# A change to a kernel

A Trainium2 kernel in raw Bass. Each change is traced through the code before it is run; then its result is given, and at the end why.

## The inputs

The reference program's inputs, by name, type and shape:

~~~text
x: float32 [12500, 64]
src: int32 [412500]
dst: int32 [412500]
edge_attr_32: float32 [412500, 32]
L0_gnn_W1: float32 [96, 128]
L0_gnn_b1: float32 [128]
L0_gnn_W2: float32 [128, 64]
L0_gnn_b2: float32 [64]
L0_gnn_W3: float32 [128, 128]
L0_gnn_b3: float32 [128]
L0_gnn_W4: float32 [128, 64]
L0_gnn_b4: float32 [64]
~~~

## The kernel

This version passes the check below. Parts that the changes do not touch are left out, as marked.

~~~python
from contextlib import ExitStack
import concourse.bass as bass
from concourse import mybir
F32 = mybir.dt.float32
BF16 = mybir.dt.bfloat16
I32 = mybir.dt.int32
ALU = mybir.AluOpType
ACT = mybir.ActivationFunctionType
AX = mybir.AxisListType
P = 128
N_NODES, F_X, F_E, HID, F_OUT = 12500, 64, 32, 128, 64
N_EDGES = 412500
EPS = 1e-5
TPG = 4
GROUP = TPG * P
GROUPS = -(-N_EDGES // GROUP)
BODY = 13
TURNS = GROUPS // BODY
PARTS = ((0, 7), (7, BODY))
WINDOW = 64
NODE_TILES = -(-N_NODES // P)
PAIRS = NODE_TILES // 2
PAIR = 2 * P
NODES_PAD = NODE_TILES * P
CHUNKS = 7
# ... lines 26 to 35 stand in the diff
    ctx = ExitStack()
    with ctx:
        def sb(name, shape, dt=F32):
            return ctx.enter_context(nc.sbuf_tensor(name, shape, dt))
        def pb(name, shape):
            return ctx.enter_context(nc.psum_tensor(name, shape, F32))
        def sem(name):
            return ctx.enter_context(nc.semaphore(name))
        agg = sb("agg", [P, 2, NODES_PAD + WINDOW])
        hT = sb("hT", [P, PAIRS, P])
        dst_rel = sb("dst_rel", [P, GROUPS * TPG])
        dst_int = dst_rel[:, :].bitcast(I32)
        base_i = sb("base_i", [1, GROUPS], I32)
        base_f = sb("base_f", [1, GROUPS])
        limit = sb("limit", [1, GROUPS])
        gat = sb("gat", [P, BODY, GROUP])
# ... lines 52 to 63 stand in the diff
        b2row = sb("b2row", [P, F_OUT])
        w3x = sb("w3x", [P, 2, HID])
        w3a = sb("w3a", [F_OUT, HID])
        w4s = sb("w4s", [P, F_OUT])
        b1b = sb("b1b", [P, HID])
        b4b = sb("b4b", [P, F_OUT])
# ... lines 70 to 75 stand in the diff
        iotaf = sb("iotaf", [P, WINDOW])
        viol = sb("viol", [P, 3])
        vsum = sb("vsum", [1, 1])
        flag = sb("flag", [1, 1], I32)
# ... lines 80 to 107 stand in the diff
        pad_zeroed = sem("pad_zeroed")
        pool_consts = sem("pool_consts")
        dve_consts = sem("dve_consts")
        iota_up = sem("iota_up")
        base_copied = sem("base_copied")
        base_spread = sem("base_spread")
        rel_ready = sem("rel_ready")
        limit_ready = sem("limit_ready")
        low_checked = sem("low_checked")
        all_checked = sem("all_checked")
# ... lines 118 to 124 stand in the diff
        ln_var = sem("ln_var")
        ln_std = sem("ln_std")
        ln_rstd = sem("ln_rstd")
        ln_scaled = sem("ln_scaled")
        h_turned = sem("h_turned")
# ... lines 130 to 137 stand in the diff
        gathered = [sem(f"gathered{s}") for s in range(BODY)]
        edge_mm = sem("edge_mm")
        summed = sem("summed")
        relued = sem("relued")
# ... lines 142 to 148 stand in the diff
        averaged = sem("averaged")
        w3_mm = sem("w3_mm")
        g_relued = sem("g_relued")
        w4_mm = sem("w4_mm")
        y_biased = sem("y_biased")
        y_ready = sem("y_ready")
        y_out = sem("y_out")
        gen_in = sem("gen_in")
        gen_gathered = sem("gen_gathered")
        gen_edge_mm = sem("gen_edge_mm")
        gen_dst_f = sem("gen_dst_f")
        gen_summed = sem("gen_summed")
        gen_relued = sem("gen_relued")
        gen_iota_up = sem("gen_iota_up")
        gen_selected = sem("gen_selected")
        gen_stepped = sem("gen_stepped")
        gen_mm = sem("gen_mm")
        gen_acc = sem("gen_acc")
        def done(i, s):
            return i * BODY + (BODY + s + 1)
        def user_before(s, bufs):
# ... lines 170 to 175 stand in the diff
            eng.wait_ge(flag_ready, 1)
            taken = eng.value_load(flag[0:1, 0:1])
            with eng.If(taken == 0):
                fast()
            with eng.Else():
                general()
# ... lines 182 to 193 stand in the diff
                             src_t[:, bass.ds(i * (BODY * TPG) + lo * TPG, (hi - lo) * TPG)])\
                  .then_inc(idx_in[h], 16)
# ... lines 196 to 211 stand in the diff
            sp.dma_start(b3c[:, :], b3.rearrange("(h a) -> h a", a=1)).then_inc(weights_in, 16)
            sp.wait_ge(pad_zeroed, 1)
# ... lines 214 to 233 stand in the diff
                    for h, (lo, hi) in enumerate(PARTS):
                        if pair is not None and h == 1:
                            node_store(pair)
                        for s in range(lo, hi):
                            sp.wait_ge(gathered[s], i * (16 * TPG) + 16 * TPG)
                        settle(sp)
                        sp.wait_ge(edge_mm, done(i, hi - 1))
                        load_part(i + 1, h)
                        if pair is not None and h == 0:
                            node_load(pair)
                with sp.Fori(0, LAG) as i:
# ... lines 245 to 254 stand in the diff
                    sp.dma_start(gen_dst_i, dst_t[:, bass.ds(k * TPG, TPG)]).then_inc(gen_in, 16)
                    sp.dma_start(edg[:, 0, :], edge_t[:, bass.ds(k * P, P)]).then_inc(gen_in, 16)
                with sp.Fori(0, PAIRS) as c:
                    node_load(c)
                    node_store(c)
# ... lines 260 to 268 stand in the diff
            pool.memset(b2row[:, :], 0.0).then_inc(pad_zeroed, 1)
            pool.memset(ident[:, :], 0.0).then_inc(pool_consts, 1)
            pool.iota(iotaf[:, :], [[1, WINDOW]], base=0, channel_multiplier=0,
                      allow_small_or_imprecise_dtypes=True).then_inc(pool_consts, 1)
            pool.iota(limit[:, :], [[PAIR, TURNS], [0, BODY]], base=-PAIR * (LAG - 1), channel_multiplier=0,
                      allow_small_or_imprecise_dtypes=True).then_inc(pool_consts, 1)
# ... lines 275 to 297 stand in the diff
                            if s == lo:
                                pool.wait_ge(idx_in[h], i * 16 + 16)
                        pool.wait_ge(window_mm, done(i, s - BODY))
                        settle(pool)
# ... lines 302 to 307 stand in the diff
                    pool.wait_ge(gen_in, k * 48 + 48)
                    settle(pool)
                    for j in range(TPG):
                        gather(0, j, gen_gathered)
# ... lines 312 to 329 stand in the diff
                   .then_inc(bias_in, 16)
            act.dma_start(b1b[:, :], b1.partition_broadcast(P)).then_inc(bias_in, 16)
# ... lines 332 to 362 stand in the diff
            act.wait_ge(weights_in, 16 * 12)
            def fast():
                def turn(i, pair):
                    for s in range(BODY):
                        act.wait_ge(summed, done(i, s))
                        nc.scalar.activation(gat[:, s, :], gat[:, s, :], ACT.Relu).then_inc(relued, 1)
                        if pair is not None and s == 5:
                            node_relu(pair)
                with act.Fori(0, LAG) as i:
                    turn(i, None)
                with act.Fori(0, EARLY_PAIRS) as c:
                    turn(c + LAG, c)
                for c in range(EARLY_PAIRS, PAIRS):
                    node_relu(c)
            def general():
                with act.Fori(0, GROUPS) as k:
                    act.wait_ge(gen_summed, k + 1)
                    nc.scalar.activation(gat[:, 0, :], gat[:, 0, :], ACT.Relu).then_inc(gen_relued, 1)
                with act.Fori(0, PAIRS) as c:
                    node_relu(c)
# ... lines 383 to 389 stand in the diff
                                      base_f[0:1, h * (GROUPS // 2):(h + 1) * (GROUPS // 2)],
                                      start=True, stop=True)
# ... lines 392 to 420 stand in the diff
                                        start=True, stop=True)
            def node_w2(c):
                cols = bass.ds(c * PAIR, PAIR)
                nc.tensor.matmul(s2_ps, w2s[:, :], agg[:, 0, cols], start=True, stop=False)
                nc.tensor.matmul(s2_ps, b2row[:, :], agg[:, 1, cols], start=False, stop=True).then_inc(w2_mm, 1)
            def node_w3(c):
                pe.wait_ge(averaged, c + 1)
                nc.tensor.matmul(g_ps, w3a[:, :], mean[:, :], start=True, stop=False)
                for q in range(2):
                    mm = nc.tensor.matmul(g_ps[:, q * P:(q + 1) * P], w3x[:, q, :],
                                          hT[:, bass.ds(c, 1), :].rearrange("p a n -> p (a n)"),
                                          start=False, stop=(q == 1))
                mm.then_inc(w3_mm, 1)
            def node_w4(c):
                pe.wait_ge(g_relued, c + 1)
                for q in range(2):
                    mm = nc.tensor.matmul(o_ps[:, q * F_OUT:(q + 1) * F_OUT], gact[:, q * P:(q + 1) * P],
                                          w4s[:, :], start=True, stop=True)
                mm.then_inc(w4_mm, 1)
            def fast():
                def window_sums(i, s):
                    pe.wait_ge(relued, done(i, s))
                    pe.wait_ge(selected, done(i, s))
                    pe.wait_ge(accumulated, done(i, user_before(s, 2)))
                    for j in range(TPG):
                        nc.tensor.matmul(wps[:, s % 2, 0:WINDOW], gat[:, s, j * P:(j + 1) * P], sel[:, s % 2, j, :],
                                         start=(j == 0), stop=(j == TPG - 1))
                    for j in range(TPG):
                        mm = nc.tensor.matmul(wps[:, s % 2, WINDOW:2 * WINDOW], onesb[:, :],
                                              sel[:, s % 2, j, :].bitcast(BF16)[:, 1::2],
                                              start=(j == 0), stop=(j == TPG - 1))
                    mm.then_inc(window_mm, 1)
                def turn(i, pair):
                    for s in range(BODY):
                        for h, (lo, hi) in enumerate(PARTS):
                            if s == lo:
                                pe.wait_ge(edg_in[h], i * 16 + 16)
# ... lines 458 to 461 left out
                        if pair is not None and s == 2:
                            pe.wait_ge(accumulated, done(i, -1))
                            node_w2(pair)
                        if pair is not None and s == 4:
                            node_w3(pair)
                        if pair is not None and s == 6:
                            node_w4(pair)
                    window_sums(i, BODY - 1)
                with pe.Fori(0, LAG) as i:
                    turn(i, None)
                with pe.Fori(0, EARLY_PAIRS) as c:
                    turn(c + LAG, c)
                pe.wait_ge(accumulated, done(TURNS, -1))
                for c in range(EARLY_PAIRS, PAIRS):
                    node_w2(c)
                    node_w3(c)
                    node_w4(c)
            def general():
                with pe.Fori(0, GROUPS) as k:
                    pe.wait_ge(gen_in, k * 48 + 48)
                    edge_products(0, 0).then_inc(gen_edge_mm, 1)
                    pe.wait_ge(gen_relued, k + 1)
                    settle(pe)
                    with pe.Fori(0, PAIRS) as b:
                        pe.wait_ge(gen_selected, k * PAIRS + b + 1)
                        for j in range(TPG):
                            nc.tensor.matmul(gen_ps[:, 0, :], gat[:, 0, j * P:(j + 1) * P], gen_sel[:, j, :],
                                             start=(j == 0), stop=(j == TPG - 1))
                        for j in range(TPG):
                            mm = nc.tensor.matmul(gen_ps[:, 1, :], onesb[:, :],
                                                  gen_sel[:, j, :].bitcast(BF16)[:, 1::2],
                                                  start=(j == 0), stop=(j == TPG - 1))
                        mm.then_inc(gen_mm, 1)
                pe.wait_ge(gen_acc, (GROUPS + 1) * PAIRS)
                with pe.Fori(0, PAIRS) as c:
                    node_w2(c)
                    node_w3(c)
                    node_w4(c)
# ... lines 500 to 505 stand in the diff
            nc.vector.memset(onesf[:, :], 1.0).then_inc(dve_consts, 1)
# ... lines 507 to 522 stand in the diff
                                               scalar=-1.0 / F_X, in1=v, op0=ALU.mult, op1=ALU.add)\
# ... lines 524 to 545 stand in the diff
                nc.vector.tensor_tensor(
                    dst_rel[:, half].rearrange("p (g j) -> p g j", j=TPG),
                    dst_int[:, half].rearrange("p (g j) -> p g j", j=TPG),
# ... lines 549 to 579 stand in the diff
                  .then_inc(cnt_clamped, 1)
                dve.wait_ge(cnt_clamped, c + 1)
                nc.vector.reciprocal(rcnt[:, :], rcnt[:, :]).then_inc(cnt_inverted, 1)
            def node_mean(c):
# ... lines 584 to 598 stand in the diff
                    rel = dst_rel[:, bass.ds(i * (BODY * TPG) + s * TPG, TPG)]
                    nc.vector.tensor_tensor(sel[:, s % 2, :, :],
                                            iota_ps.unsqueeze(1).to_broadcast([P, TPG, WINDOW]),
                                            rel.unsqueeze(2).to_broadcast([P, TPG, WINDOW]), ALU.is_equal)\
                      .then_inc(selected, 1)
                def add_sources(i, s):
                    dve.wait_ge(edge_mm, done(i, s))
                    dve.wait_ge(gathered[s], i * (16 * TPG) + 16 * TPG)
                    nc.vector.tensor_tensor(gat[:, s, :], mps[:, s % 2, :], gat[:, s, :], ALU.add).then_inc(summed, 1)
                def accumulate(i, s):
                    base = dve.value_load(base_i[0:1, bass.ds(i * BODY + s, 1)], min_val=0, max_val=NODES_PAD)
                    dve.wait_ge(window_mm, done(i, s))
                    dve.wait_ge(accumulated, done(i, s - 1))
                    window = agg[:, :, bass.ds(base, WINDOW)]
                    nc.vector.tensor_tensor(window,
                                            wps[:, s % 2, 0:2 * WINDOW].rearrange("p (c w) -> p c w", c=2),
                                            window, ALU.add).then_inc(accumulated, 1)
                def turn(i, pair):
                    for s in range(BODY):
                        select(i, s)
                        add_sources(i, s)
                        if s >= 1:
                            accumulate(i, s - 1)
                        if pair is not None and s == 1:
                            node_counts(pair)
                        if pair is not None and s == 3:
                            node_mean(pair)
                        if pair is not None and s == 7:
                            node_result(pair)
                    accumulate(i, BODY - 1)
                with dve.Fori(0, LAG) as i:
                    turn(i, None)
                with dve.Fori(0, EARLY_PAIRS) as c:
                    turn(c + LAG, c)
                dve.wait_ge(accumulated, done(TURNS, -1))
# ... lines 634 to 640 stand in the diff
                    dve.wait_ge(gen_in, k * 48 + 48)
                    nc.vector.tensor_copy(gen_dst, gen_dst_i).then_inc(gen_dst_f, 1)
                    dve.wait_ge(gen_edge_mm, k + 1)
                    dve.wait_ge(gen_gathered, k * (16 * TPG) + 16 * TPG)
                    nc.vector.tensor_tensor(gat[:, 0, :], mps[:, 0, :], gat[:, 0, :], ALU.add).then_inc(gen_summed, 1)
                    dve.wait_ge(gen_dst_f, k + 1)
# ... lines 647 to 658 stand in the diff
                with dve.Fori(0, PAIRS) as c:
                    node_counts(c)
                    node_mean(c)
                    node_result(c)
            path(dve, fast, general)
def kernel(x, src, dst, edge_attr_32, L0_gnn_W1, L0_gnn_b1, L0_gnn_W2, L0_gnn_b2, L0_gnn_W3, L0_gnn_b3,
           L0_gnn_W4, L0_gnn_b4):
    import numpy as np
    import concourse.bacc as bacc
    from concourse.bass_utils import run_bass_kernel_spmd
    x_pad = np.zeros((NODES_PAD, F_X), np.float32)
    x_pad[:N_NODES] = np.asarray(x)
    src_pad = np.zeros(GROUPS * GROUP, np.int32)
    src_pad[:N_EDGES] = np.asarray(src)
    dst_pad = np.full(GROUPS * GROUP, N_NODES, np.int32)
    dst_pad[:N_EDGES] = np.asarray(dst)
    edge_pad = np.zeros((GROUPS * GROUP, F_E), np.float32)
    edge_pad[:N_EDGES] = np.asarray(edge_attr_32)
    arrays = {
        "x_t": x_pad.reshape(NODE_TILES, P, F_X).transpose(1, 0, 2).reshape(P, NODE_TILES * F_X),
        "src_t": src_pad.reshape(GROUPS * TPG, P).T,
        "dst_t": dst_pad.reshape(GROUPS * TPG, P).T,
        "edge_t": edge_pad.reshape(GROUPS, TPG, P, F_E).transpose(1, 3, 0, 2).reshape(TPG * F_E, GROUPS * P),
        "w1": L0_gnn_W1, "b1": L0_gnn_b1, "w2": L0_gnn_W2, "b2": L0_gnn_b2,
        "w3": L0_gnn_W3, "b3": L0_gnn_b3, "w4": L0_gnn_W4, "b4": L0_gnn_b4,
    }
    arrays = {f"in_{name}": np.ascontiguousarray(a) for name, a in arrays.items()}
    nc = bacc.Bacc("TRN2", target_bir_lowering=False, num_devices=1)
    args = [nc.dram_tensor(name, a.shape, mybir.dt.from_np(a.dtype), kind="ExternalInput").ap()
            for name, a in arrays.items()]
    y = nc.dram_tensor("out_y", (P, NODE_TILES * F_OUT), F32, kind="ExternalOutput").ap()
    gnn_layer(nc, *args, y)
    r = run_bass_kernel_spmd(nc, [arrays], core_ids=[0])
    y_np = np.asarray(r.results[0]["out_y"])
    return np.ascontiguousarray(y_np.reshape(P, NODE_TILES, F_OUT).transpose(1, 0, 2).reshape(NODES_PAD, F_OUT)[:N_NODES])
~~~

## The check

Each version is built for the chip and then run in the instruction-level simulator with its race detector on. The run must end, and the outputs must be finite and agree with the reference within bounds. A version can fail by a data race, a semaphore race, a deadlock, NaN or inf, wrong values, a read of memory that it has not written, or a refusal by the build. The simulator fills memory that was never written with NaN and refuses most reads of bytes that still belong to an earlier tile. The race detector takes semaphore waits and drains, with what follows from them, as order. Queue order serves between TensorE's matmuls and transposes, except in the row-tile case below; on another engine it does not order a compute instruction's write after an earlier compute instruction's read, whatever the distance. It also counts as data races, when nothing orders them, two engines on one PSUM bank and 32-partition quadrant, reads included; two matmuls from different row tiles of one tiling mode into one bank and quadrant; and two Pool instructions in which different Q7 cores both read or both write the same 16 partitions, the cores being counted from each operand's start partition. A wait on an engine's compute instruction covers its earlier compute instructions. Most reads of SBUF or PSUM bytes last written under another tensor's name are refused, padding included.

## Change 1, to the kernel above

~~~diff
--- before.py
+++ after.py
@@ -26,10 +26,14 @@
 CPAIRS = PAIRS // CHUNKS
 CTILES = 2 * CPAIRS
 CCOLS = CTILES * F_X
-LAG = 15
+X_BUFS = 3
+PIECES = ((0, 2), (2, 4), (4, 6), (6, 7))
+TURNED = ((0, 4), (4, 7))
+HALVES = ((0, 8), (8, 14))
+LAG = 14
 EARLY_PAIRS = TURNS - LAG
 assert GROUPS == TURNS * BODY and NODE_TILES == 2 * PAIRS and PAIRS == CHUNKS * CPAIRS
-assert CHUNKS % 2 == 1
+assert PIECES[-1][1] == TURNED[-1][1] == CPAIRS and HALVES[-1][1] == CTILES
 def gnn_layer(nc, x_t, src_t, dst_t, edge_t, w1, b1, w2, b2, w3, b3, w4, b4, y_t):
     proj = nc.dram_tensor("projected_nodes", [NODES_PAD, HID], F32, kind="Internal").ap()
     proj_tiles = proj.rearrange("(i p) h -> p i h", p=P)
@@ -52,12 +56,11 @@
         edg = sb("edg", [P, BODY, P])
         idx = sb("idx", [P, BODY * TPG], I32)
         sel = sb("sel", [P, 2, TPG, WINDOW])
-        xin = sb("xin", [P, 2, CCOLS])
         sq = sb("sq", [P, CCOLS])
         lnsum = sb("lnsum", [P, CTILES])
         lnvar = sb("lnvar", [P, CTILES])
         lnstd = sb("lnstd", [P, CTILES])
-        lnrstd = sb("lnrstd", [P, CTILES])
+        lnrstd = sb("lnrstd", [P, 2, CTILES])
         w1x = sb("w1x", [P, 2 * HID])
         w1e = sb("w1e", [P, TPG, HID])
         w2s = sb("w2s", [P, F_OUT])
@@ -70,6 +73,7 @@
         b3c = sb("b3c", [P, 1])
         epsc = sb("epsc", [P, 1])
         windc = sb("windc", [P, 1])
+        zero = sb("zero", [P, 1])
         ident = sb("ident", [P, P])
         onesf = sb("onesf", [P, P])
         onesb = sb("onesb", [P, P], BF16)
@@ -80,28 +84,28 @@
         rcnt = sb("rcnt", [F_OUT, PAIR])
         mean = sb("mean", [F_OUT, PAIR])
         gact = sb("gact", [P, PAIR])
-        xpair = sb("xpair", [P, 2 * F_X])
+        xpair = sb("xpair", [P, 2, 2 * F_X])
         ypair = sb("ypair", [P, 2 * F_OUT])
         slots = gat[:, :, :].rearrange("p s n -> p (s n)")
         pout = slots[:, 0:2 * CTILES * HID].rearrange("p (b i h) -> p b i h", b=2, h=HID)
-        trash = slots[:, 2 * CTILES * HID:2 * CTILES * HID + GROUPS * TPG // 2].bitcast(BF16)
+        xin = slots[:, 2 * CTILES * HID:2 * CTILES * HID + X_BUFS * CCOLS].rearrange("p (b n) -> p b n", b=X_BUFS)
+        trash = edg[:, :, :].rearrange("p g e -> p (g e)").bitcast(BF16)[:, 0:GROUPS * TPG]
         gen_iota = slots[:, 1 * GROUP:1 * GROUP + PAIR]
         gen_sel = slots[:, 2 * GROUP:4 * GROUP].rearrange("p (j w) -> p j w", j=TPG)
         gen_dst = slots[:, 4 * GROUP:4 * GROUP + TPG]
         gen_dst_i = slots[:, 5 * GROUP:5 * GROUP + TPG].bitcast(I32)
-        mps = pb("mps", [P, 2, GROUP])
-        wps = pb("wps", [P, 2, 512])
-        ips = pb("ips", [P, 512])
-        nps = pb("nps", [P, 3, 512])
-        iota_ps = ips[:, 0:WINDOW]
-        s2_ps = nps[0:F_OUT, 0, 0:PAIR]
-        g_ps = nps[:, 1, 0:PAIR]
-        o_ps = nps[:, 2, 0:2 * F_OUT]
-        tps = mps[:, :, :].rearrange("p b (q n) -> p b q n", q=4)
-        ups = wps
-        base_ps = nps[:, 0:2, 0:GROUPS // 2]
-        viol_ps = nps[0:1, 2, 0:3]
-        gen_ps = wps[:, 0, :].rearrange("p (c n) -> p c n", c=2)
+        banks = pb("banks", [P, 8, 512])
+        mps = banks[:, 0:2, :]
+        wps = banks[:, 2:4, :]
+        iota_ps = banks[:, 4, 0:WINDOW]
+        s2_ps = banks[0:F_OUT, 5, 0:PAIR]
+        g_ps = banks[:, 6, 0:PAIR]
+        o_ps = banks[:, 7, 0:2 * F_OUT]
+        tps = banks[:, 0:2, :].rearrange("p b (q n) -> p b q n", n=P)
+        ups = [banks[:, k, :] for k in (2, 3, 5, 6)]
+        base_ps = banks[:, 5:7, 0:GROUPS // 2]
+        viol_ps = banks[0:1, 7, 0:3]
+        gen_ps = banks[:, 2, :].rearrange("p (c n) -> p c n", c=2)
         weights_in = sem("weights_in")
         bias_in = sem("bias_in")
         dst_in = sem("dst_in")
@@ -118,7 +122,7 @@
         viol_summed = sem("viol_summed")
         vsum_ready = sem("vsum_ready")
         flag_ready = sem("flag_ready")
-        x_in = [sem(f"x_in{b}") for b in range(2)]
+        x_in = [sem(f"x_in{b}") for b in range(X_BUFS)]
         ln_sum = sem("ln_sum")
         ln_centred = sem("ln_centred")
         ln_squared = sem("ln_squared")
@@ -130,8 +134,9 @@
         h_kept = sem("h_kept")
         projected = sem("projected")
         biased = sem("biased")
-        proj_out = [sem(f"proj_out{b}") for b in range(2)]
-        agg_zeroed = sem("agg_zeroed")
+        proj_out = [[sem(f"proj_out{b}{half}") for half in range(2)] for b in range(2)]
+        agg_zeroed_pool = sem("agg_zeroed_pool")
+        agg_zeroed_act = sem("agg_zeroed_act")
         settled = sem("settled")
         idx_in = [sem(f"idx_in{h}") for h in range(2)]
         edg_in = [sem(f"edg_in{h}") for h in range(2)]
@@ -142,7 +147,7 @@
         selected = sem("selected")
         window_mm = sem("window_mm")
         accumulated = sem("accumulated")
-        xpair_in = sem("xpair_in")
+        xpair_in = [sem(f"xpair_in{b}") for b in range(2)]
         cnt_clamped = sem("cnt_clamped")
         cnt_inverted = sem("cnt_inverted")
         w2_mm = sem("w2_mm")
@@ -170,6 +175,16 @@
             if s >= bufs:
                 return s - bufs
             return max(q for q in range(BODY) if q % bufs == s % bufs) - BODY
+        def table_written(eng):
+            for b in range(2):
+                for half in range(2):
+                    eng.wait_ge(proj_out[b][half], 16 * ((CHUNKS + 1 - b) // 2))
+        agg_flat = agg[:, :, :].rearrange("p c n -> p (c n)")
+        clear = agg_flat.shape[1] // (2 * CHUNKS)
+        assert clear * 2 * CHUNKS <= agg_flat.shape[1] < (clear + 1) * 2 * CHUNKS
+        def cleared(part):
+            lo = part * clear
+            return agg_flat[:, lo:lo + clear] if part < 2 * CHUNKS - 1 else agg_flat[:, lo:]
         def settle(eng):
             eng.sem_inc(settled, 1)
         def path(eng, fast, general):
@@ -182,12 +197,16 @@
         block = ctx.enter_context(nc.Block())
         @block.sync
         def _(sp):
-            def load_x(c, b):
-                sp.dma_start(xin[:, b, :], x_t[:, bass.ds(c * CCOLS, CCOLS)]).then_inc(x_in[b], 16)
-            def store_proj(c, b, pieces_before):
-                sp.wait_ge(biased, pieces_before + 4)
-                sp.dma_start(proj_tiles[:, bass.ds(c * CTILES, CTILES), :], pout[:, b, :, :])\
-                  .then_inc(proj_out[b], 16)
+            def load_x(c):
+                if c >= X_BUFS:
+                    sp.wait_ge(h_turned, 2 * (c - X_BUFS) + 2)
+                sp.dma_start(xin[:, c % X_BUFS, :], x_t[:, c * CCOLS:(c + 1) * CCOLS])\
+                  .then_inc(x_in[c % X_BUFS], 16)
+            def store_proj(c):
+                for half, (lo, hi) in enumerate(HALVES):
+                    sp.wait_ge(biased, 4 * c + 2 * half + 2)
+                    sp.dma_start(proj_tiles[:, c * CTILES + lo:c * CTILES + hi, :], pout[:, c % 2, lo:hi, :])\
+                      .then_inc(proj_out[c % 2][half], 16)
             def load_part(i, h):
                 lo, hi = PARTS[h]
                 sp.dma_start(idx[:, lo * TPG:hi * TPG],
@@ -196,16 +215,17 @@
                 sp.dma_start(edg[:, lo:hi, :].rearrange("p g e -> p (g e)"),
                              edge_t[:, bass.ds(i * (BODY * P) + lo * P, (hi - lo) * P)])\
                   .then_inc(edg_in[h], 16)
-            def node_load(c):
-                sp.dma_start(xpair[:, :], x_t[:, bass.ds(c * (2 * F_X), 2 * F_X)]).then_inc(xpair_in, 16)
+            def node_load(c, buf=0):
+                sp.dma_start(xpair[:, buf, :], x_t[:, bass.ds(c * (2 * F_X), 2 * F_X)]).then_inc(xpair_in[buf], 16)
             def node_store(c):
                 sp.wait_ge(y_ready, c + 1)
                 sp.dma_start(y_t[:, bass.ds(c * (2 * F_OUT), 2 * F_OUT)], ypair[:, :]).then_inc(y_out, 16)
                 sp.wait_ge(y_out, c * 16 + 16)
                 settle(sp)
-            load_x(0, 0)
+            load_x(0)
+            load_x(1)
             sp.dma_start(dst_int, dst_t).then_inc(dst_in, 16)
-            load_x(1, 1)
+            load_x(2)
             sp.dma_start(w2s[:, :], w2).then_inc(weights_in, 16)
             sp.dma_start(w3a[:, :], w3[F_X:F_X + F_OUT, :]).then_inc(weights_in, 16)
             sp.dma_start(w4s[:, :], w4).then_inc(weights_in, 16)
@@ -214,20 +234,12 @@
             for j in range(TPG):
                 sp.dma_start(w1e[j * F_E:(j + 1) * F_E, j, :], w1[F_X:F_X + F_E, :]).then_inc(weights_in, 16)
             sp.dma_start(b4b[:, :], b4.partition_broadcast(P)).then_inc(weights_in, 16)
-            def next_chunk(c, b, load=True):
-                sp.wait_ge(h_turned, c * 2 + 2)
-                if load:
-                    load_x(c + 2, b)
-                store_proj(c, b, c * 4)
-            with sp.Fori(0, (CHUNKS - 3) // 2) as j:
-                next_chunk(j * 2, 0)
-                next_chunk(j * 2 + 1, 1)
-            next_chunk(CHUNKS - 3, 0)
-            next_chunk(CHUNKS - 2, 1, load=False)
-            store_proj(CHUNKS - 1, 0, (CHUNKS - 1) * 4)
-            sp.wait_ge(proj_out[0], 16 * ((CHUNKS + 1) // 2))
-            sp.wait_ge(proj_out[1], 16 * (CHUNKS // 2))
+            for c in range(CHUNKS):
+                if c + X_BUFS < CHUNKS:
+                    load_x(c + X_BUFS)
+                store_proj(c)
             def fast():
+                sp.wait_ge(all_checked, 1)
                 load_part(0, 0)
                 load_part(0, 1)
                 def turn(i, pair):
@@ -245,10 +257,14 @@
                     turn(i, None)
                 with sp.Fori(0, EARLY_PAIRS - 1) as c:
                     turn(c + LAG, c)
-                for c in range(EARLY_PAIRS - 1, PAIRS):
-                    node_load(c)
-                    node_store(c)
+                node_load(EARLY_PAIRS - 1)
+                for c in range(EARLY_PAIRS, PAIRS):
+                    node_load(c, 1)
+                    node_store(c - 1)
+                node_store(PAIRS - 1)
             def general():
+                sp.wait_ge(all_checked, 1)
+                table_written(sp)
                 with sp.Fori(0, GROUPS) as k:
                     sp.wait_ge(gen_acc, (k + 1) * PAIRS)
                     sp.dma_start(idx[:, 0:TPG], src_t[:, bass.ds(k * TPG, TPG)]).then_inc(gen_in, 16)
@@ -260,9 +276,6 @@
             path(sp, fast, general)
         @block.gpsimd
         def _(pool):
-            piece = agg[:, :, :].rearrange("p c n -> p (c n)")
-            zeros = 2 * (NODES_PAD + WINDOW) // (CHUNKS + 1)
-            assert zeros * (CHUNKS + 1) == 2 * (NODES_PAD + WINDOW)
             pool.memset(w1e[:, :, :], 0.0).then_inc(pad_zeroed, 1)
             pool.memset(w1x[:, :], 0.0).then_inc(pad_zeroed, 1)
             pool.memset(w3x[:, :, :], 0.0).then_inc(pad_zeroed, 1)
@@ -275,23 +288,22 @@
             pool.wait_ge(pool_consts, 3)
             pool.affine_select(out=ident[:, :], in_=ident[:, :], compare_op=ALU.not_equal, fill=1.0, base=0,
                                pattern=[[-1, P]], channel_multiplier=1).then_inc(pool_consts, 1)
-            pool.memset(piece[:, 0:zeros], 0.0).then_inc(agg_zeroed, 1)
-            def scale(c, b):
+            for c in range(CHUNKS):
+                if c < 2:
+                    pool.memset(cleared(2 * c), 0.0).then_inc(agg_zeroed_pool, 1)
                 pool.wait_ge(ln_rstd, c + 1)
-                v = xin[:, b, :].rearrange("p (i f) -> p i f", f=F_X)
-                pool.tensor_tensor(v, v, lnrstd[:, :].unsqueeze(2).to_broadcast([P, CTILES, F_X]), ALU.mult)\
+                v = xin[:, c % X_BUFS, :].rearrange("p (i f) -> p i f", f=F_X)
+                pool.tensor_tensor(v, v, lnrstd[:, c % 2, :].unsqueeze(2).to_broadcast([P, CTILES, F_X]), ALU.mult)\
                     .then_inc(ln_scaled, 1)
-                pool.memset(piece[:, bass.ds((c + 1) * zeros, zeros)], 0.0).then_inc(agg_zeroed, 1)
-            for c in range(CHUNKS):
-                scale(c, c % 2)
-            pool.wait_ge(proj_out[0], 16 * ((CHUNKS + 1) // 2))
-            pool.wait_ge(proj_out[1], 16 * (CHUNKS // 2))
+                if c >= 2:
+                    pool.memset(cleared(2 * c), 0.0).then_inc(agg_zeroed_pool, 1)
             def gather(s, j, signal):
                 pool.indirect_dma_start(
                     out=gat[:, s, j * P:(j + 1) * P], out_offset=None, in_=proj[:, :],
                     in_offset=bass.IndirectOffsetOnAxis(ap=idx[:, s * TPG + j:s * TPG + j + 1], axis=0))\
                     .then_inc(signal, 16)
             def fast():
+                table_written(pool)
                 with pool.Fori(0, TURNS) as i:
                     for s in range(BODY):
                         for h, (lo, hi) in enumerate(PARTS):
@@ -302,6 +314,7 @@
                         for j in range(TPG):
                             gather(s, j, gathered[s])
             def general():
+                table_written(pool)
                 pool.iota(gen_iota, [[1, PAIR]], base=0, channel_multiplier=0,
                           allow_small_or_imprecise_dtypes=True).then_inc(gen_iota_up, 1)
                 with pool.Fori(0, GROUPS) as k:
@@ -312,18 +325,20 @@
             path(pool, fast, general)
         @block.scalar
         def _(act):
-            def square(c, b):
+            def square(c):
                 act.wait_ge(ln_centred, c + 1)
-                nc.scalar.activation(sq[:, :], xin[:, b, :], ACT.Square).then_inc(ln_squared, 1)
+                if c >= 1:
+                    act.wait_ge(ln_var, c)
+                nc.scalar.activation(sq[:, :], xin[:, c % X_BUFS, :], ACT.Square).then_inc(ln_squared, 1)
             def std(c):
                 act.wait_ge(ln_var, c + 1)
                 nc.scalar.activation(lnstd[:, :], lnvar[:, :], ACT.Sqrt, bias=epsc[:, :], scale=1.0 / F_X)\
                   .then_inc(ln_std, 1)
-            def keep(c):
-                for t, (lo, hi) in enumerate(((0, 4), (4, CPAIRS))):
-                    act.wait_ge(h_turned, c * 2 + t + 1)
-                    nc.scalar.activation(hT[:, bass.ds(c * CPAIRS + lo, hi - lo), :], tps[:, t, 0:hi - lo, :],
-                                         ACT.Relu).then_inc(h_kept, 1)
+            def keep(c, t):
+                act.wait_ge(h_turned, 2 * c + t + 1)
+                lo, hi = TURNED[t]
+                nc.scalar.activation(hT[:, c * CPAIRS + lo:c * CPAIRS + hi, :], tps[:, t, 0:hi - lo, :], ACT.Relu)\
+                  .then_inc(h_kept, 1)
             act.wait_ge(pad_zeroed, 4)
             for q in range(2):
                 act.dma_start(w1x[q * F_X:(q + 1) * F_X, q * HID:(q + 1) * HID], w1[0:F_X, :])\
@@ -332,31 +347,31 @@
             for q in range(2):
                 act.dma_start(w3x[q * F_X:(q + 1) * F_X, q, :], w3[0:F_X, :]).then_inc(weights_in, 16)
             act.dma_start(b2row[0:1, :], b2.rearrange("(a n) -> a n", a=1)).then_inc(weights_in, 16)
-            act.wait_ge(dve_consts, 3)
-            square(0, 0)
+            act.wait_ge(dve_consts, 4)
+            square(0)
             std(0)
+            square(1)
+            std(1)
             act.wait_ge(rel_ready, 2)
             nc.scalar.activation(trash, dst_rel[:, :], ACT.Relu, scale=-1.0, accum_out=viol[:, 0:1])\
               .then_inc(low_checked, 1)
-            act.wait_ge(low_checked, 1)
-            nc.scalar.activation(trash, dst_rel[:, :], ACT.Relu, bias=windc[:, :], accum_out=viol[:, 1:2])\
-              .then_inc(all_checked, 1)
-            act.wait_ge(limit_ready, 1)
-            nc.scalar.activation(base_f[:, :], limit[:, :], ACT.Relu, accum_out=viol[0:1, 2:3])\
-              .then_inc(all_checked, 1)
-            square(1, 1)
-            keep(0)
-            std(1)
-            with act.Fori(0, (CHUNKS - 1) // 2 - 1) as j:
-                for b in range(2):
-                    c = j * 2 + b
-                    square(c + 2, b)
-                    keep(c + 1)
+            for c in range(CHUNKS):
+                if c + 2 < CHUNKS:
+                    square(c + 2)
+                keep(c, 0)
+                keep(c, 1)
+                if c + 2 < CHUNKS:
                     std(c + 2)
-            square(CHUNKS - 1, 0)
-            keep(CHUNKS - 2)
-            std(CHUNKS - 1)
-            keep(CHUNKS - 1)
+                if c == 0:
+                    act.wait_ge(low_checked, 1)
+                    nc.scalar.activation(trash, dst_rel[:, :], ACT.Relu, bias=windc[:, :], accum_out=viol[:, 1:2])\
+                      .then_inc(all_checked, 1)
+                    act.wait_ge(limit_ready, 1)
+                    nc.scalar.activation(base_f[:, :], limit[:, :], ACT.Relu, accum_out=viol[0:1, 2:3])\
+                      .then_inc(all_checked, 1)
+                part = cleared(2 * c + 1)
+                nc.scalar.activation(part, zero[:, :].to_broadcast([P, part.shape[1]]), ACT.Copy)\
+                  .then_inc(agg_zeroed_act, 1)
             def node_relu(c):
                 act.wait_ge(w3_mm, c + 1)
                 nc.scalar.activation(gact[:, :], g_ps, ACT.Relu, bias=b3c[:, :]).then_inc(g_relued, 1)
@@ -383,7 +398,7 @@
             path(act, fast, general)
         @block.tensor
         def _(pe):
-            pe.wait_ge(dve_consts, 3)
+            pe.wait_ge(dve_consts, 4)
             pe.wait_ge(base_copied, 2)
             for h in range(2):
                 mm = nc.tensor.matmul(base_ps[:, h, :], onesf[0:1, :],
@@ -392,29 +407,36 @@
             mm.then_inc(base_spread, 1)
             pe.wait_ge(pool_consts, 4)
             pe.wait_ge(bias_in, 48)
-            def project(c, b, first=False):
-                pe.wait_ge(ln_scaled, c + 1)
-                for t, (lo, hi) in enumerate(((0, 4), (4, CPAIRS))):
-                    if not first:
-                        pe.wait_ge(h_kept, c * 2 + (t - 1))
-                    for q in range(lo, hi):
-                        mm = nc.tensor.transpose(tps[:, t, q - lo, :], xin[:, b, q * P:(q + 1) * P], ident[:, :])
-                    mm.then_inc(h_turned, 1)
-                for u in range(4):
-                    pe.wait_ge(h_kept, c * 2 + (1 if u < 2 else 2))
-                    if not (first and u < 2):
-                        pe.wait_ge(biased, c * 4 + (u - 1))
-                    for q in range(2 * u, min(2 * u + 2, CPAIRS)):
-                        mm = nc.tensor.matmul(ups[:, u % 2, (q % 2) * PAIR:(q % 2 + 1) * PAIR],
-                                              hT[:, c * CPAIRS + q, :], w1x[:, :], start=True, stop=True)
-                    mm.then_inc(projected, 1)
-            project(0, 0, first=True)
-            for c in range(1, CHUNKS):
-                project(c, c % 2)
-            pe.wait_ge(all_checked, 2)
-            nc.tensor.matmul(viol_ps, onesf[:, 0:1], viol[:, :], start=True, stop=True).then_inc(viol_summed, 1)
+            pe.wait_ge(rel_ready, 2)
+            def project(c, u):
+                pe.wait_ge(h_kept, 2 * c + (1 if u < 2 else 2))
+                if c >= 1:
+                    pe.wait_ge(biased, 4 * (c - 1) + u + 1)
+                for k, q in enumerate(range(*PIECES[u])):
+                    mm = nc.tensor.matmul(ups[u][:, k * PAIR:(k + 1) * PAIR], hT[:, c * CPAIRS + q, :], w1x[:, :],
+                                          start=True, stop=True)
+                mm.then_inc(projected, 1)
+            def turn_over(c, t):
+                if t == 0:
+                    pe.wait_ge(ln_scaled, c + 1)
+                if c >= 1:
+                    pe.wait_ge(h_kept, 2 * (c - 1) + t + 1)
+                lo, hi = TURNED[t]
+                for q in range(lo, hi):
+                    mm = nc.tensor.transpose(tps[:, t, q - lo, :], xin[:, c % X_BUFS, q * P:(q + 1) * P], ident[:, :])
+                mm.then_inc(h_turned, 1)
+            for c in range(CHUNKS):
+                turn_over(c, 0)
+                turn_over(c, 1)
+                for u in range(len(PIECES)):
+                    project(c, u)
+                if c == 2:
+                    pe.wait_ge(all_checked, 2)
+                    nc.tensor.matmul(viol_ps, onesf[:, 0:1], viol[:, :], start=True, stop=True)\
+                      .then_inc(viol_summed, 1)
             pe.wait_ge(weights_in, 16 * 12)
-            pe.wait_ge(agg_zeroed, CHUNKS + 1)
+            pe.wait_ge(agg_zeroed_pool, CHUNKS)
+            pe.wait_ge(agg_zeroed_act, CHUNKS)
             pe.wait_ge(biased, 4 * CHUNKS)
             def edge_products(buf, s):
                 return nc.tensor.matmul(mps[:, buf, :], edg[:, s, :], w1e[:, :, :].rearrange("p j h -> p (j h)"),
@@ -500,6 +522,7 @@
             path(pe, fast, general)
         @block.vector
         def _(dve):
+            dve.sem_inc(gen_stepped, 1)
             for group_sem in (edge_mm, summed, relued, selected, window_mm, accumulated):
                 dve.sem_inc(group_sem, BODY)
             dve.sem_inc(gen_acc, PAIRS)
@@ -507,16 +530,13 @@
             nc.vector.memset(epsc[:, :], EPS).then_inc(dve_consts, 1)
             nc.vector.memset(windc[:, :], -float(WINDOW - 1)).then_inc(dve_consts, 1)
             nc.vector.memset(onesb[:, :], 1.0)
+            nc.vector.memset(zero[:, :], 0.0).then_inc(dve_consts, 1)
             nc.vector.memset(viol[:, :], 0.0).then_inc(dve_consts, 1)
-            dve.wait_ge(dst_in, 16)
-            first_dst = dst_int[0:1, 0:GROUPS * TPG:TPG]
-            nc.vector.tensor_copy(base_i[:, :], first_dst).then_inc(base_copied, 1)
-            nc.vector.tensor_copy(base_f[:, :], first_dst).then_inc(base_copied, 1)
-            dve.wait_ge(pool_consts, 3)
-            nc.vector.tensor_copy(iota_ps, iotaf[:, :]).then_inc(iota_up, 1)
-            def centre(c, b, occ):
-                v = xin[:, b, :].rearrange("p (i f) -> p i f", f=F_X)
-                dve.wait_ge(x_in[b], occ * 16 + 16)
+            def centre(c):
+                v = xin[:, c % X_BUFS, :].rearrange("p (i f) -> p i f", f=F_X)
+                dve.wait_ge(x_in[c % X_BUFS], 16 * (c // X_BUFS) + 16)
+                if c >= 1:
+                    dve.wait_ge(ln_centred, c)
                 nc.vector.tensor_reduce(lnsum[:, :], v, AX.X, ALU.add).then_inc(ln_sum, 1)
                 dve.wait_ge(ln_sum, c + 1)
                 nc.vector.scalar_tensor_tensor(out=v, in0=lnsum[:, :].unsqueeze(2).to_broadcast([P, CTILES, F_X]),
@@ -524,22 +544,34 @@
                   .then_inc(ln_centred, 1)
             def variance(c):
                 dve.wait_ge(ln_squared, c + 1)
+                if c >= 1:
+                    dve.wait_ge(ln_std, c)
                 nc.vector.tensor_reduce(lnvar[:, :], sq[:, :].rearrange("p (i f) -> p i f", f=F_X), AX.X, ALU.add)\
                   .then_inc(ln_var, 1)
-            def inverse(c, first=False):
+            def inverse(c):
                 dve.wait_ge(ln_std, c + 1)
-                if not first:
-                    dve.wait_ge(ln_scaled, c)
-                nc.vector.reciprocal(lnrstd[:, :], lnstd[:, :]).then_inc(ln_rstd, 1)
-            def bias(c, b, pieces):
-                for u in pieces:
-                    n = min(2, CPAIRS - 2 * u)
-                    dve.wait_ge(projected, c * 4 + (u + 1))
-                    nc.vector.tensor_tensor(
-                        pout[:, b, 4 * u:4 * u + 2 * n, :],
-                        ups[:, u % 2, 0:n * PAIR].rearrange("p (i h) -> p i h", h=HID),
-                        b1b[:, :].unsqueeze(1).to_broadcast([P, 2 * n, HID]), ALU.add).then_inc(biased, 1)
-            centre(0, 0, 0)
+                if c >= 2:
+                    dve.wait_ge(ln_scaled, c - 1)
+                nc.vector.reciprocal(lnrstd[:, c % 2, :], lnstd[:, :]).then_inc(ln_rstd, 1)
+            def bias(c, u):
+                lo, hi = PIECES[u]
+                dve.wait_ge(projected, 4 * c + u + 1)
+                if c >= 2 and u % 2 == 0:
+                    dve.wait_ge(proj_out[c % 2][u // 2], 16 * (c // 2))
+                nc.vector.tensor_tensor(
+                    pout[:, c % 2, 2 * lo:2 * hi, :],
+                    ups[u][:, 0:(hi - lo) * PAIR].rearrange("p (i h) -> p i h", h=HID),
+                    b1b[:, :].unsqueeze(1).to_broadcast([P, 2 * (hi - lo), HID]), ALU.add).then_inc(biased, 1)
+            centre(0)
+            centre(1)
+            variance(0)
+            inverse(0)
+            dve.wait_ge(dst_in, 16)
+            first_dst = dst_int[0:1, 0:GROUPS * TPG:TPG]
+            nc.vector.tensor_copy(base_f[:, :], first_dst).then_inc(base_copied, 1)
+            nc.vector.tensor_copy(base_i[:, :], first_dst).then_inc(base_copied, 1)
+            variance(1)
+            inverse(1)
             dve.wait_ge(base_spread, 1)
             for h in range(2):
                 half = slice(h * GROUPS * TPG // 2, (h + 1) * GROUPS * TPG // 2)
@@ -549,31 +581,28 @@
                     base_ps[:, h, :].unsqueeze(2).to_broadcast([P, GROUPS // 2, TPG]), ALU.subtract)\
                   .then_inc(rel_ready, 1)
             dve.wait_ge(base_copied, 2)
+            dve.wait_ge(pool_consts, 3)
             nc.vector.tensor_tensor(limit[:, :], limit[:, :], base_f[:, :], ALU.subtract).then_inc(limit_ready, 1)
-            variance(0)
-            inverse(0, first=True)
+            nc.vector.tensor_copy(iota_ps, iotaf[:, :]).then_inc(iota_up, 1)
             dve.wait_ge(bias_in, 48)
-            def step(c, b, occ, reuse):
-                centre(c + 1, 1 - b, occ)
-                if reuse is not None:
-                    dve.wait_ge(proj_out[b], reuse)
-                bias(c, b, (0, 1))
-                variance(c + 1)
-                bias(c, b, (2, 3))
-                inverse(c + 1)
-            dve.wait_ge(all_checked, 1)
-            step(0, 0, 0, None)
-            step(1, 1, 1, None)
-            with dve.Fori(1, (CHUNKS - 1) // 2) as j:
-                step(j * 2, 0, j, j * 16)
-                step(j * 2 + 1, 1, j + 1, j * 16)
-            dve.wait_ge(proj_out[0], 16 * (CHUNKS // 2))
-            bias(CHUNKS - 1, 0, (0, 1, 2, 3))
-            dve.wait_ge(viol_summed, 1)
-            nc.vector.tensor_reduce(vsum[:, :], viol_ps, AX.X, ALU.add).then_inc(vsum_ready, 1)
-            dve.wait_ge(vsum_ready, 1)
-            nc.vector.tensor_scalar(flag[:, :], vsum[:, :], 1.0, None, ALU.min).then_inc(flag_ready, 1)
-            dve.wait_ge(agg_zeroed, CHUNKS + 1)
+            for c in range(CHUNKS):
+                if c + 2 < CHUNKS:
+                    centre(c + 2)
+                bias(c, 0)
+                bias(c, 1)
+                if c + 2 < CHUNKS:
+                    variance(c + 2)
+                bias(c, 2)
+                bias(c, 3)
+                if c + 2 < CHUNKS:
+                    inverse(c + 2)
+                if c == 3:
+                    dve.wait_ge(viol_summed, 1)
+                    nc.vector.tensor_reduce(vsum[:, :], viol_ps, AX.X, ALU.add).then_inc(vsum_ready, 1)
+                    dve.wait_ge(vsum_ready, 1)
+                    nc.vector.tensor_scalar(flag[:, :], vsum[:, :], 1.0, None, ALU.min).then_inc(flag_ready, 1)
+            dve.wait_ge(agg_zeroed_pool, CHUNKS)
+            dve.wait_ge(agg_zeroed_act, CHUNKS)
             dve.wait_ge(iota_up, 1)
             def node_counts(c):
                 nc.vector.tensor_scalar(rcnt[:, :], agg[0:F_OUT, 1, bass.ds(c * PAIR, PAIR)], 1.0, None, ALU.max)\
@@ -584,15 +613,17 @@
                 dve.wait_ge(w2_mm, c + 1)
                 dve.wait_ge(cnt_inverted, c + 1)
                 nc.vector.tensor_tensor(mean[:, :], s2_ps, rcnt[:, :], ALU.mult).then_inc(averaged, 1)
-            def node_result(c):
+            def node_result(c, buf=0):
                 dve.wait_ge(w4_mm, c + 1)
-                dve.wait_ge(xpair_in, c * 16 + 16)
+                dve.wait_ge(xpair_in[buf], (c - buf * EARLY_PAIRS) * 16 + 16)
+                if buf:
+                    dve.wait_ge(y_out, c * 16)
                 nc.vector.tensor_tensor(ypair[:, :].rearrange("p (i f) -> p i f", f=F_OUT),
                                         o_ps.rearrange("p (i f) -> p i f", f=F_OUT),
                                         b4b[:, :].unsqueeze(1).to_broadcast([P, 2, F_OUT]), ALU.add)\
                   .then_inc(y_biased, 1)
                 dve.wait_ge(y_biased, c + 1)
-                nc.vector.tensor_tensor(ypair[:, :], ypair[:, :], xpair[:, :], ALU.add).then_inc(y_ready, 1)
+                nc.vector.tensor_tensor(ypair[:, :], ypair[:, :], xpair[:, buf, :], ALU.add).then_inc(y_ready, 1)
             def fast():
                 def select(i, s):
                     dve.wait_ge(window_mm, done(i, user_before(s, 2)))
@@ -634,7 +665,7 @@
                 for c in range(EARLY_PAIRS, PAIRS):
                     node_counts(c)
                     node_mean(c)
-                    node_result(c)
+                    node_result(c, 1)
             def general():
                 dve.wait_ge(gen_iota_up, 1)
                 with dve.Fori(0, GROUPS) as k:
@@ -647,12 +678,12 @@
                     settle(dve)
                     with dve.Fori(0, PAIRS) as b:
                         dve.wait_ge(gen_acc, k * PAIRS + b + PAIRS)
+                        dve.wait_ge(gen_stepped, k * PAIRS + b + 1)
                         nc.vector.tensor_tensor(gen_sel, gen_iota.unsqueeze(1).to_broadcast([P, TPG, PAIR]),
                                                 gen_dst.unsqueeze(2).to_broadcast([P, TPG, PAIR]), ALU.is_equal)\
                           .then_inc(gen_selected, 1)
+                        dve.wait_ge(gen_mm, k * PAIRS + b + 1)
                         nc.vector.tensor_scalar(gen_dst, gen_dst, -float(PAIR), None, ALU.add).then_inc(gen_stepped, 1)
-                        dve.wait_ge(gen_stepped, k * PAIRS + b + 1)
-                        dve.wait_ge(gen_mm, k * PAIRS + b + 1)
                         pair_sums = agg[:, :, bass.ds(b * PAIR, PAIR)]
                         nc.vector.tensor_tensor(pair_sums, gen_ps, pair_sums, ALU.add).then_inc(gen_acc, 1)
                 dve.wait_ge(gen_acc, (GROUPS + 1) * PAIRS)
~~~

### Trace

1. Hunks in order.
   - LAG goes 15→14, with new PIECES, TURNED and HALVES.
   - `xin` becomes a view of `gat` with three buffers. `lnrstd` and `xpair` get two buffers, `zero` is added, and `trash` moves to `edg`.
   - PSUM becomes one tensor `banks`, with `ups` on banks 2, 3, 5, 6.
   - Semaphores `x_in`×3, `proj_out`×2×2, `agg_zeroed_pool/act` and `xpair_in`×2 replace the old ones.
   - SP: unrolled loads and stores, `all_checked` and `table_written` waits, new tail.
   - Pool: half the clearing, and scale.
   - ACT: reordered, clears the other half of `agg`.
   - PE: new `project` and `turn_over`.
   - DVE: new order, `gen_stepped` starts at 1, the step comes after `gen_mm`.

2. Sizes. GROUPS=806, TURNS=62, NODE_TILES=98, PAIRS=49, CPAIRS=7, CTILES=14, CCOLS=896. `pout` takes columns 0..3583 of `gat` and `xin` 3584..6271, of 6656. `trash` needs 3224 bf16; `edg` gives 3328. SBUF use shrinks by the 7168 bytes of the old `xin`, against under 600 added. `banks` is 16 KiB per partition, which the Trainium skill's PSUM page gives as the whole buffer (eight banks of 2 KiB). Every matmul output stays in one bank.

3. `dve_consts`: onesf 1, epsc 2, windc 3, zero 4, viol 5. ACT and PE wait for 4, so `zero` is written before the Copy reads it. Is `viol` written before ACT accumulates into it? `act.wait_ge(rel_ready, 2)` is met by later DVE instructions, which cover its memset.

4. `xin` reuse. `load_x(3)` waits h_turned 2, both transposes of chunk 0; load_x(6) waits 8. Earlier readers are DVE centre, ACT square, then Pool scale, chained by ln_centred, ln_squared, ln_var, ln_std, ln_rstd and ln_scaled to h_turned. `x_in[0]` is awaited at 16, 32, 48 for chunks 0, 3, 6, and one load at a time is in flight on it. Closed by those waits.

5. Layer-norm buffers.
   - `lnsum`: centre(c) waits ln_centred c.
   - `sq`: square(c) waits ln_var c.
   - `lnvar`: variance(c) waits ln_std c.
   - `lnrstd[c%2]`: inverse(c) waits ln_scaled c-1, the scale of c-2.
   - `lnstd` has no direct wait on ln_rstd. Can std(2) overwrite it under inverse(1)? std(2) waits ln_var 3; variance(2) is issued on DVE after inverse(1), and a wait covers earlier instructions. It cannot.

6. PSUM in setup. base_ps uses banks 5 and 6; DVE reads them up to rel_ready 2, for which PE waits before any `project`. Transposes of chunk c into bank t wait h_kept 2(c-1)+t+1, exactly keep(c-1,t). project(c,u) waits biased 4(c-1)+u+1, exactly bias(c-1,u). Pieces 0 and 1 need pairs 0..3 (h_kept 2c+1), pieces 2 and 3 need 4..6 (2c+2). Bank 4 holds iota only, bank 7 viol. The main path's banks 0..7 are opened by `biased` 28. No bank is shared at once.

7. `pout` and the stores. Half 0 is tiles 0..7 (pieces 0, 1), half 1 tiles 8..13. bias(2,0) waits proj_out[0][0] 16, bias(4,0) 32, bias(6,2) proj_out[0][1] 48. The store for chunk 2 follows bias(2,·), so no other increment can meet the 16. `table_written` asks 16·4 for b=0 and 16·3 for b=1: four and three stores. Pool waits for it before gathering, which orders both the DRAM read and the overwriting of `pout` and `xin`.

8. Could the setup deadlock? ACT: square 0, std 0, square 1, std 1, rel_ready. DVE: centre 0, 1, variance 0, inverse 0, base copies, variance 1, inverse 1, base_spread. PE supplies base_spread from base_copied 2. DVE c=0: centre(2) needs x_in[2], loaded at start; bias(0,0) needs keep(0,0), which follows square(2), needing ln_centred 3. c=1: centre(3) needs load_x(3), needing h_turned 2. c=3: centre(5) needs load_x(5), issued after store(1), at h_turned 6. c=4: centre(6) needs load_x(6), after store(2), at h_turned 8; chunk 3's scale is already possible. PE's all_checked 2 after chunk 2 comes from ACT's c=0 trip; DVE's viol_summed wait is at c=3. No cycle.

9. `trash` in `edg`. The first write is followed by a low_checked wait before the second. SP waits all_checked 1, the second trash write, before load_part or the general DMA into `edg`. The name is still `edg`, and the DMA rewrites what PE reads.

10. Clearing. agg has 25216 columns and clear=1801; part 13 runs 23413..25215. Pool takes even parts, ACT odd, seven increments each, and PE and DVE await both. The ACT Copy reads a step-0 SBUF fp32 view, a legal operand.

11. LAG 14. At turn i=c+14 node pair c ends at 256(c+1)=256(i-13), exactly what `limit` demands of each base. At turn 61 that is 12288; edges evenly spread give base about 12303, at any rate a failed test only selects `general`. EARLY_PAIRS=48, so turns 14..61 carry pairs 0..47.

12. Tail. SP runs turns 0..60, then loads pair 47 into buffer 0 after node_store(46), whose y_out wait also frees `ypair`. It loads 48 into buffer 1, stores 47, then 48. node_result(48,1) waits xpair_in[1] at (48-48)·16+16=16 and y_out 768, so store 47 is done with `ypair`. PE's node_w2(48) waits accumulated done(62,-1), after node_mean(47). No circular wait.

13. General. Is `gen_dst` protected now? The step waits gen_mm, so the select that read it is done; the next select waits gen_stepped k·49+b+1, with initial 1, hence the prior step. The copy of group k+1 follows gen_in, which SP issues after gen_acc (k+2)·49, and those adds stand after the last step. gen_sel and gen_iota lie in `pout`'s bytes: gen_iota_up follows Pool's table_written. The gen_dst_i DMA follows SP's.

14. hT slices are disjoint by chunk, and Pool operands all start at partition 0, so each core keeps its partitions. The riskiest new access is the overlay of `xin` and `pout` under the gathers; `table_written(pool)` closes it, with `lnstd` next, closed by variance(c) standing after inverse(c-1). No fault was found; the forecast is a pass.

Verdict before the run: it passes the check (chance of passing: 87 in 100).

### Result

The version passed the check.

## Why change 1 passed

A near version failed with a semaphore race:

~~~text
SemaphoreRace: DVE (I-2524) waits for semaphore $160 xpair_in >= 768, which can be met by SP (I-241) (incremented it to 768) and also by SP (I-242) (incremented it to 784): on hardware the wait may pass after either.
~~~

From that version to this one:

~~~diff
--- before.py
+++ after.py
@@ -148,5 +148,5 @@
         window_mm = sem("window_mm")
         accumulated = sem("accumulated")
-        xpair_in = sem("xpair_in")
+        xpair_in = [sem(f"xpair_in{b}") for b in range(2)]
         cnt_clamped = sem("cnt_clamped")
         cnt_inverted = sem("cnt_inverted")
@@ -217,5 +217,5 @@
                   .then_inc(edg_in[h], 16)
             def node_load(c, buf=0):
-                sp.dma_start(xpair[:, buf, :], x_t[:, bass.ds(c * (2 * F_X), 2 * F_X)]).then_inc(xpair_in, 16)
+                sp.dma_start(xpair[:, buf, :], x_t[:, bass.ds(c * (2 * F_X), 2 * F_X)]).then_inc(xpair_in[buf], 16)
             def node_store(c):
                 sp.wait_ge(y_ready, c + 1)
@@ -616,5 +616,7 @@
             def node_result(c, buf=0):
                 dve.wait_ge(w4_mm, c + 1)
-                dve.wait_ge(xpair_in, c * 16 + 16)
+                dve.wait_ge(xpair_in[buf], (c - buf * EARLY_PAIRS) * 16 + 16)
+                if buf:
+                    dve.wait_ge(y_out, c * 16)
                 nc.vector.tensor_tensor(ypair[:, :].rearrange("p (i f) -> p i f", f=F_OUT),
                                         o_ps.rearrange("p (i f) -> p i f", f=F_OUT),
~~~

The weak spot is the store tail, where `node_load(EARLY_PAIRS - 1)` and then `node_load(c, 1)` are issued before `node_store(c - 1)`, so the loads of pairs 47 and 48 are in flight together.

In the near version both loads increment one `xpair_in`. The DVE wait for pair 47 is 47·16+16 = 768. The load of pair 47 brings the semaphore to 768 and that of pair 48 to 784, and the message names exactly these two values. The DMA skill page gives the same rule: when two DMAs in flight share a semaphore, increments of the later one can fill the count of the earlier.

Here `xpair_in[buf]` separates them. Semaphore 0 receives pairs 0 to 47 and ends at 768. Its last load is issued only after `node_store(46)` has waited for its `y_out`. Semaphore 1 receives pair 48 alone and is awaited at (48-48)·16+16 = 16.

The early load also means that its arrival no longer shows that store 47 has finished reading `ypair`. The added `dve.wait_ge(y_out, c * 16)` asks for 768, which is 48 stores, before pair 48 overwrites it. The message does not show that second hazard in the near version (not run separately). It follows from the code.

On a chip. No chip run of this version is shown, and a pass in the simulator leaves that open.

The trace in hindsight. The forecast was right. Step 12 decided it: it takes the order of the tail loads, the 16 on `xpair_in[1]` and the 768 on `y_out`. It does not work out the 768 on `xpair_in[0]`, nor ask what one shared semaphore would allow, so the near fault is closed only in part. Steps 4 and 7 apply the same test to `x_in` and `proj_out`, and their counts recompute. Step 11 rests on an assumption of evenly spread edges, about 12303 against 12288. A failed test would select `general`, and the pass does not say which path ran.

To carry over. When a DMA load is moved ahead so that two are in flight, check that each has its own semaphore, or that every increment which a wait on a shared one does not count is ordered after that wait or after the increments it counts, and look for any buffer reuse that the load's old position used to order, here `ypair` against the earlier store.
